# A change to a kernel

A Trainium2 kernel in Tile. Each change is traced through the code before it is run; then its result is given, and at the end why.

## The inputs

From the reference program:

~~~python
kernel_name = 'mk_gnn_preln_d1_gnn_r16_673c24'
~~~

The reference program's inputs, by name, type and shape:

~~~text
x: float32 [1024, 512]
src: int32 [16384]
dst: int32 [16384]
L0_gnn_cond: float32 [16, 256, 512]
L0_gnn_bn_w: float32 [512]
L0_gnn_bn_b: float32 [512]
L0_gnn_gcn_in_w: float32 [512, 512]
L0_gnn_gcn_in_b: float32 [512]
L0_gnn_gcn_out_w: float32 [512, 512]
L0_gnn_gcn_out_b: float32 [512]
L0_gnn_Wq: float32 [4, 512, 512]
L0_gnn_Wk: float32 [4, 512, 512]
L0_gnn_Wv: float32 [4, 512, 512]
L0_gnn_Wo: float32 [4, 512, 512]
L0_gnn_ln2_w: float32 [4, 512]
L0_gnn_ln2_b: float32 [4, 512]
L0_gnn_ln3_w: float32 [4, 512]
L0_gnn_ln3_b: float32 [4, 512]
L0_gnn_geglu_w: float32 [4, 512, 4096]
L0_gnn_geglu_b: float32 [4, 4096]
L0_gnn_ffo_w: float32 [4, 2048, 512]
L0_gnn_ffo_b: float32 [4, 512]
~~~

## The kernel

This version passes the check below. Parts that the changes do not touch are left out, as marked.

~~~python
from contextlib import ExitStack, contextmanager, nullcontext
from itertools import islice
import concourse.bass as bass
import concourse.tile as tile
from concourse import mybir
from concourse.masks import make_identity
from concourse._compat import with_exitstack
F32 = mybir.dt.float32
F16 = mybir.dt.float16
BF16 = mybir.dt.bfloat16
F32R = mybir.dt.float32r
I32 = mybir.dt.int32
# ... lines 13 to 48 left out
):
# ... lines 50 to 54 left out
    L = Wq.shape[0]
# ... lines 56 to 58 left out
    NB = N // P
    KC = D // P
# ... lines 61 to 68 left out
    slots = ctx.enter_context(tc.tile_pool(name="slots", bufs=35))
# ... lines 70 to 74 left out
    psum = ctx.enter_context(tc.tile_pool(name="psum", bufs=8, space=bass.MemoryType.PSUM))
    @contextmanager
    def waiting_for(ins, engine):
        traced = nc.cur_bb.bb.instructions
        n = len(traced)
        yield
        for i in traced[n:]:
            if i.engine == engine:
                tc.add_manual_dep(i, ins.ins.name, mybir.DependencyInfo(
                    mybir.DependencyClass.Sync, mybir.DependencyReason.DATA))
# ... lines 85 to 88 left out
        before = next((i for i in reversed(traced) if i.engine == engine), None)
# ... lines 90 to 97 left out
    def behind_traced(*engines):
        traced = nc.cur_bb.bb.instructions
        n = len(traced)
        last = {e: next(i for i in reversed(traced) if i.engine == e) for e in engines}
        yield
        for i in traced[n:]:
            if i.engine in last:
                tc.add_manual_dep(i, last[i.engine].name, mybir.DependencyInfo(
                    mybir.DependencyClass.NoSync, mybir.DependencyReason.DATA))
    def bank(name):
        return psum.tile([P, 512], F32, tag="bank", name=name)
# ... lines 109 to 111 left out
        return slots.tile([P, 2, 512], F32, tag="slot", name=name)
    def slots_of(n, name):
        return [slot(f"{name}_{i}") for i in range(n)]
    def load_w(w2d, name):
        w = slots_of(2, name)
        for i in range(2):
            load_w.last = nc.sync.dma_start(
# ... lines 119 to 131 left out
    def rsqrt(var, name, eps=0.0):
        k = var.shape[1]
        def t(n, dtype=F32):
            return small.tile([P, k], dtype, tag=f"rs_{n}{k}", name=f"{n}_{name}",
                              bufs=4 if k == 1 or n == "y" else 2)
        v = t("v")
        rsqrt.first = nc.vector.tensor_scalar(v, var, float(eps), None, OP.add)
        y = t("y")
        nc.vector.tensor_scalar(y.bitcast(I32), v.bitcast(I32), -0.5, RSQRT_SEED, OP.mult, OP.add)
        for third in (True, False):
            a, b, y2 = t("a"), t("b"), t("y")
            nc.vector.scalar_tensor_tensor(a, y, -0.5, v, OP.mult, OP.mult)
            if third:
                nc.vector.scalar_tensor_tensor(b, a, CUBIC, y, OP.mult, OP.mult)
                c = t("c")
                nc.vector.scalar_tensor_tensor(c, b, 2.5 / CUBIC, b, OP.add, OP.mult)
                nc.vector.scalar_tensor_tensor(y2, c, 1.875, y, OP.add, OP.mult)
            else:
                nc.vector.tensor_tensor(b, a, y, OP.mult)
                rsqrt.last = nc.vector.scalar_tensor_tensor(y2, b, 1.5, y, OP.add, OP.mult)
            y = y2
        return y
# ... lines 154 to 158 left out
    def deviations(mv, name):
        return rsqrt(mv.rearrange("p (n c) -> p n c", c=2)[:, :, 1], name, EPS)
# ... lines 161 to 167 left out
    def scaled(xts, mv, rstd, name, to=None):
        xns = []
        for i, xt in enumerate(xts):
            xn = to[i] if to else t512(f"xn_{name}_{i}")
            scaled.last = nc.vector.tensor_scalar(xn, xt, mv[:, 2 * i:2 * i + 1],
# ... lines 173 to 177 left out
    def transposed(t, name, each=lambda ins: ins):
        pt = bank(f"tr_{name}")
        for k in range(4):
            transposed.last = each(nc.tensor.transpose(pt[:, k * P:(k + 1) * P],
# ... lines 182 to 205 left out
    def turn_cond(g, by=(0, 1), each=lambda ins: ins):
        t = slots_of(2, f"ct_0_{g}")
        for i, ctile in enumerate(raw_conds.pop(g)):
            pt = four(transposed(ctile, f"cond_{g}_{i}", each))
            for k in range(2):
# ... lines 211 to 213 left out
                else:
                    nc.scalar.copy(to, of)
        raw_x[0, g] = t
    raw_conds, raw_x = {}, {}
# ... lines 218 to 254 left out
    def right_parts(x, name, room=None):
        parts = [slots_of(len(x), f"{n}_{name}") for n in ("bh", "bl", "bs")]
        for i, (h, l, s, x) in enumerate(zip(*parts, x)):
            nc.scalar.mul(twelve_bits(h), x, INWARD / TINY)
            for k in range(2):
# ... lines 260 to 266 left out
                else:
                    right_parts.last = nc.vector.scalar_tensor_tensor(
                        twelve_bits(s)[:, k, :], hk, -TINY, lk, OP.mult, OP.add)
        return parts
    def split_cond(g, behind=None):
        if g < NG:
            conds[g] = [[], [], []]
            for i, x in enumerate(raw_x.pop((0, g))):
                with tc.issue_after(behind.ins) if behind and i else nullcontext():
# ... lines 276 to 279 left out
    def plain(to, left, c, right, of=range(KC)):
        for k in of:
            nc.tensor.matmul(to, left[k // 2][:, k % 2, c * P:(c + 1) * P],
                             right[k // 2][:, k % 2, :], start=k == 0, stop=k == KC - 1)
    class Twelve:
# ... lines 285 to 296 left out
        def begin(self):
            self.bank = bank(self.name)
            self.multiply(0, True, False)
            self.multiply(1, False, True)
            nc.scalar.mul(self.bank, self.bank, 1.0 + TINY)
        def end(self):
# ... lines 303 to 305 left out
            else:
                nc.scalar.copy(self.to(), self.bank)
    def staggered(units, beside):
        for i, u in enumerate(units):
            u.begin()
# ... lines 311 to 332 left out
    gp = graph.enter_context(tc.tile_pool(name="graph", bufs=1))
# ... lines 334 to 341 left out
    raw_wk = load_w(Wk[0], "wk_0")
    fetch_cond(1)
    w_in = load_w(gcn_in_w, "w_in")
    raw_wv = load_w(Wv[0], "wv_0")
# ... lines 346 to 353 left out
    at = 0
# ... lines 355 to 375 left out
    first = gp.tile([P, 2], F32, name="first")
    nc.vector.scalar_tensor_tensor(first[:, 0:1], tid, float(STEP), side[:, 0:1], OP.mult,
                                   OP.subtract)
    nc.vector.scalar_tensor_tensor(first[:, 0:1], first[:, 0:1], 0.0, win[:, 1:2], OP.max, OP.min)
    nc.vector.tensor_tensor(first[:, 1:2], first[:, 0:1], win[:, 0:1], OP.add)
# ... lines 381 to 390 left out
    nc.vector.tensor_scalar(edges_f[:, 1, :], edges_f[:, 1, :], first[:, 0:1], None, OP.subtract)
# ... lines 392 to 395 left out
    nc.vector.tensor_tensor(outside[:, 0:1], ends[:, 0:1], first[:, 0:1], OP.is_lt)
    outside_last = nc.vector.tensor_tensor(outside[:, 1:2], ends[:, 1:2], first[:, 1:2], OP.is_ge)
# ... lines 398 to 407 left out
    nc.scalar.copy(edges_t, pe[:, :2 * P].rearrange("p (a b) -> p a b", a=2))
# ... lines 409 to 415 left out
    nc.scalar.copy(cols, pc[:, :n_cols])
    nc.scalar.copy(gcols, pg[:, :P])
    ids_made = nc.scalar.copy(ids, ids_f)
    (_, load_act, load_pe, load_dve, _), (unsorted,) = nc.values_load_multi_w_load_instructions(total_out, min_val=0,
                                                                   max_val=2 * P)
    with tc.issue_after(load_pe.ins), tc.issue_after(load_act.ins):
        turn_cond(0, (0, 0))
    cond_turned = transposed.last
    h0T = [slots_of(2, f"h0T{i}") for i in range(2)]
    with tc.issue_after(outside_last.ins):
        mean, root = moments(xb, "x", x_mean.rearrange("p a b -> p (a b)"))
    with tc.issue_after(numbered.ins):
        nc.gpsimd.tensor_copy(x_root, root)
    for nb, xn in enumerate(scaled(xb, mean, root, "x", xb)):
        with tc.issue_after(cond_turned.ins):
            pt = transposed(xn, f"x{nb}")
        c0 = (nb % 4) * P
        for k in range(2):
            with tc.issue_after(ids_made.ins):
# ... lines 435 to 443 left out
    brs = rsqrt(bmv[:, :, 1], "bn", EPS)
# ... lines 445 to 481 left out
    pdeg = bank("deg")
    HALF = P // 2
    def degrees(d, of, part):
# ... lines 485 to 488 left out
        degrees.last = nc.tensor.matmul(pdeg[:, d:d + 1], of_d, ones, start=True, stop=True,
                                        skip_group_check=True)
    def low_hot(t, name):
        hot = gp.tile([P, P], BF16, tag="low", name=name, bufs=5)
        nc.vector.tensor_scalar(hot, ids[:, :P], low_t[:, t:t + 1], None, OP.is_equal)
        return hot
    def low_hots(t, n):
        off = gp.tile([P, n, P], BF16, tag="off", name=f"off_{t}", bufs=2)
        for i in range(n):
            nc.scalar.activation(off[:, i, :], ids[:, :P], AF.Abs, bias=minus_low[:, t + i:t + i + 1])
        nc.scalar.activation(off, off, AF.Relu, bias=1.0, scale=-1.0)
        return [off[:, i, :] for i in range(n)]
    acc, counted, lows = {}, {}, {}
    def touched(t):
        f = first_of[t]
        return range(f // HALF, (f + win_of[t] - 1) // HALF + 1)
    def count(t):
        if t % 8 == 0:
            lows.update(zip(range(t + 4, t + 8), low_hots(t + 4, 4)))
        low = lows.pop(t) if t in lows else low_hot(t, f"lo_{t}")
        of_t = gp.tile([P, NB * WIN], BF16, tag="hot", name=f"hot_{t}", bufs=10)[:, :NB * win_of[t]]
        nc.vector.tensor_scalar(of_t, ids[:, :NB * win_of[t]], key_t[:, t:t + 1], None, OP.is_equal)
        hot = of_t.rearrange("p (s n) -> p s n", s=NB)
        for j in touched(t):
            begun = j in acc
            if not begun:
                acc[j] = bank(f"cs_{j}")
            done = t + 1 == ET or j not in touched(t + 1)
            n0, n1 = max(first_of[t], j * HALF), min(first_of[t] + win_of[t], (j + 1) * HALF)
            to = acc[j].rearrange("p (s n) -> p s n", n=HALF)
            if done:
                nc.tensor.matmul(to[:, j // 2, :], ident_16,
                                 ident_16[:, j % 2 * HALF:(j % 2 + 1) * HALF],
                                 start=False, stop=False, skip_group_check=True)
            nc.tensor.matmul(to[:, :, n0 - j * HALF:n1 - j * HALF],
                             low, hot[:, :, n0 - first_of[t]:n1 - first_of[t]],
                             start=not begun, stop=done, skip_group_check=True)
            if done:
                nc.scalar.copy(counts[j // 2][:, :, j % 2 * HALF:(j % 2 + 1) * HALF], to)
                counted[j] = t
        for j, when in list(counted.items()):
            if t - when >= 8:
                if j % 2:
                    degrees(j // 2, C[j // 2], t512(f"part_{j // 2}"))
                del counted[j]
    def count_any():
        pe = bank("edges_any")
        for i, of in enumerate((edges_f[:, 2, :], high)):
            nc.tensor.transpose(pe[:, i * P:(i + 1) * P], of, ident)
        both = hall[:, 0, :2 * ET].rearrange("p (a t) -> p a t", a=2)
        nc.vector.tensor_copy(both, pe[:, :2 * P].rearrange("p (a b) -> p a b", a=2))
        masks = by_sources(hall[:, 1:3, :])
        for s in range(NB):
            nc.vector.tensor_scalar(masks[:, s, :], both[:, 1, :], float(s), None, OP.is_equal)
        for quarter in range(4):
            of = [bank(f"ca_{quarter}_{s}") for s in range(4)]
            n0 = quarter * 2 * P
            for t in range(ET):
                low = low_hot(t, f"la_{quarter}_{t}")
                for s in range(NB):
                    hot = gp.tile([P, 2 * P], BF16, tag="hot", name=f"ha_{quarter}_{t}_{s}",
                                  bufs=10)
                    nc.vector.tensor_scalar(hot, ids[:, n0:n0 + 2 * P], both[:, 0, t:t + 1],
                                            masks[:, s, t:t + 1], OP.is_equal, OP.mult)
                    c0 = s % 2 * 2 * P
                    nc.tensor.matmul(of[s // 2][:, c0:c0 + 2 * P], low, hot,
                                     start=(t == 0 and s % 2 == 0),
                                     stop=(t == ET - 1 and s % 2 == 1), skip_group_check=True)
            for q in range(2):
                d = 2 * quarter + q
                c0 = (d % 2 * 2 + q) * P
                nc.tensor.matmul(of[d // 2][:, c0:c0 + P], ident_16, ident_16,
                                 start=False, stop=True, skip_group_check=True)
            whole = [hall[:, 3:5, :], hall[:, 5:7, :]]
            for s in range(4):
                for i in range(2):
                    for q in range(2):
                        nc.scalar.copy(by_sources(whole[q])[:, 2 * s + i, :],
                                       of[s][:, (2 * i + q) * P:(2 * i + q + 1) * P])
            for q in range(2):
                d = 2 * quarter + q
                degrees(d, whole[q], hall[:, 7, :])
                nc.scalar.copy(C[d].bitcast(F32R), whole[q])
                nc.vector.tensor_tensor(whole[q], whole[q], C[d], OP.subtract)
                nc.sync.dma_start(left_dram[d].rearrange("p (a b) -> p a b", a=2), whole[q])
        root = rsqrt(pdeg[:, :NB], "deg_any")
        begin_h()
        add_left(sums, hs_in, h, root, "in")
    def begin_h():
        nc.sync.dma_start(hall, bass.AP(tensor=gcn_in_b.tensor, offset=gcn_in_b.offset,
                                        ap=[[0, P], [0, NB], [1, D]]))
    def add_left(left, rows, to, root, name):
        for d in range(NB):
            nc.sync.dma_start(left.rearrange("p a b -> p (a b)"), left_dram[d])
            pl = bank(f"left_{name}_{d}")
            for s in range(NB):
                of = by_sources(left)[:, s, :]
                nc.vector.tensor_scalar(of, of, root[:, s:s + 1], None, OP.mult)
                nc.tensor.matmul(pl, of, rows[s], start=(s == 0), stop=(s == NB - 1))
            nc.vector.scalar_tensor_tensor(to[d], pl, root[:, d:d + 1], to[d], OP.mult, OP.add)
    begin_h()
    hs_in = rows_of("hs_in")
    steps = (step for nb in range(NB)
             for step in project_steps(nb, h0T, w_in, "in",
                                       lambda nb, ph: nc.scalar.copy(hs_in[nb], ph)))
    turn_cond(1, (0, 0))
    begun = {n: slots_of(2, f"{n}_begun") for n in ("k0", "v0", "k1")}
    def begin(n, c, left, right):
        a = bank(f"begun_{n}_{c}")
        plain(a, left, c, right)
        nc.scalar.copy(begun[n][c // 2][:, c % 2, :], a)
    with tc.issue_after(shifted_last.ins):
        for c in range(2):
            begin("k0", c, raw_wk, raw_x[0, 0])
    with ExitStack() as behind:
        for begun_by in (scaled_last, shifted_last):
            behind.enter_context(tc.issue_after(begun_by.ins))
        for t in range(ET):
            if t % (ET // (NB * KC)) == 0:
                next(steps)
            count(t)
# ... lines 610 to 628 stand in the diff
        for ds in [(0, 1), *((d,) for d in range(2, NB))]:
            pa = [bank(f"agg_{name}_{d}") for d in ds]
            for s in range(NB):
                for d, to in zip(ds, pa):
                    for i, part in enumerate(parts):
                        nc.tensor.matmul(to, counts[d][:, s, :], part[s],
                                         start=(s == 0 and i == 0),
                                         stop=(s == NB - 1 and i == 1))
            for d, to in zip(ds, pa):
                emit(d, to)
    def aggregate_turned(pa, counts, parts, sources, half, stop):
        for k in range(KC):
            for s in sources:
                for i, part in enumerate(parts):
                    nc.tensor.matmul(pa[k], part[s][:, k * P:(k + 1) * P],
                                     counts[s][:, half * 512:(half + 1) * 512],
                                     start=s == 0 and i == 0,
                                     stop=stop and s == sources[-1] and i == 1,
                                     skip_group_check=True)
            yield k
    def add_left_turned(left, rows, pas):
        for d in range(NB):
            nc.sync.dma_start(left.rearrange("p a b -> p (a b)"), left_dram[d])
            c0 = d % 4 * P
            for k in range(KC):
                for part in rows:
                    for s in range(NB):
                        nc.tensor.matmul(pas[d // 4][k][:, c0:c0 + P],
                                         part[s][:, k * P:(k + 1) * P], by_sources(left)[:, s, :],
                                         start=False, stop=False, skip_group_check=True)
    graph.close()
    parts_pool = graph.enter_context(tc.tile_pool(name="parts", bufs=NB))
    high_rows = [parts_pool.tile([P, 512], F32, tag="high", name=f"high_{nb}") for nb in range(NB)]
    parts_in = of_twelve_bits(high_rows), of_twelve_bits(rows_of("hs_low"))
    for nb in range(NB):
        own, hi = hs_in[nb], high_rows[nb]
        if nb == NB - 1:
            nc.scalar.mul(own, own, root[:, nb:nb + 1])
            nc.scalar.copy(parts_in[0][nb], own)
            last_low = nc.gpsimd.tensor_tensor(parts_in[1][nb], own, hi, OP.subtract)
        else:
            nc.scalar.mul(parts_in[0][nb], own, root[:, nb:nb + 1])
            nc.vector.scalar_tensor_tensor(parts_in[1][nb], own, root[:, nb:nb + 1], hi,
                                           OP.mult, OP.subtract)
    nc.gpsimd.tensor_copy(dinv, root)
    def into_h(d, pa):
        nc.vector.scalar_tensor_tensor(h[d], pa, root[:, d:d + 1], h[d], OP.mult, OP.add)
    def acc_tile(name):
        return accs.tile([P, 512], F32, tag="acc", name=name)
    def turn(xn, to_halves, c0, wcol, bcol, name, by=(0, 1), each=lambda ins: ins):
        pt = transposed(xn, name, each)
        for k in range(KC):
            to = to_halves[k // 2][:, k % 2, c0:c0 + P]
            of = pt[:, k * P:(k + 1) * P]
            w, b = cols[:, wcol + k:wcol + k + 1], cols[:, bcol + k:bcol + k + 1]
            if by[k % 2]:
                nc.vector.tensor_scalar(to, of, w, b, OP.mult, OP.add)
            else:
                nc.scalar.activation(to, of, AF.Identity, bias=b, scale=w)
    def scores(l, g, qT, kT):
        c0 = (g % 4) * P
        probs = {}
        banks = [bank(f"sc_{l}_{g}_{u}") for u in range(4)]
        for c2 in range(2):
            for a in range(2):
                for j in range(2):
                    pj = slice(j * DH, (j + 1) * DH)
                    for b in range(2):
                        pin(nc.tensor.matmul(
                            banks[2 * c2 + j][b * NPG:(b + 1) * NPG, a * M:(a + 1) * M],
                            qT[g // 4][c2][pj, a, c0 + b * NPG:c0 + (b + 1) * NPG],
                            kT[c2][pj, a, b * M:(b + 1) * M], start=True, stop=True))
        nmax = {}
        def largest(u):
            if u < 4:
                nmax[u] = small.tile([P, 2], F32, tag="nmax", name=f"nmax_{l}_{g}_{u}")
                nc.vector.tensor_reduce(nmax[u], banks[u].rearrange("p (a m) -> p a m", a=2),
                                        AX.X, OP.max, negate=True)
        largest(0)
        largest(1)
        for u in range(4):
# ... lines 710 to 719 left out
            for a in range(2):
                scores.last = nc.vector.tensor_scalar(pr3[:, a, :], pr3[:, a, :], inv[:, a:a + 1],
# ... lines 722 to 724 left out
    def mix(l, g, probs, v, hooks, each=pin):
# ... lines 726 to 740 left out
        for c2 in range(2):
            pTs = []
            for j in range(2):
# ... lines 744 to 748 left out
                else:
                    nc.scalar.copy(pT, pt)
# ... lines 751 to 757 left out
        mix.last = nc.scalar.mul(twelve_bits(high), po, INWARD * TINY)
        def rest():
            nc.vector.scalar_tensor_tensor(twelve_bits(low), high, -1.0 / TINY, po, OP.mult, OP.add)
            mix.last = nc.vector.tensor_tensor(twelve_bits(third), high, low, OP.subtract)
            return parts
        return rest
    def attn_out(l, g, left, right, each=lambda ins: ins):
# ... lines 765 to 776 left out
    def out_parts(l, wo):
# ... lines 778 to 785 left out
        for k in range(2):
# ... lines 787 to 789 left out
            for i in range(2):
                out_parts.last = nc.vector.scalar_tensor_tensor(
# ... lines 792 to 801 left out
    def staged(l):
# ... lines 803 to 847 left out
        for j in range(KC):
            flow = split(j, fetch(j))
            for _ in range(2 if j < PLAIN else 4):
                yield
                with behind_traced(mybir.EngineType.DVE, mybir.EngineType.Activation):
# ... lines 853 to 911 left out
    def split_left(x, h, l, s, t):
# ... lines 913 to 916 left out
        for at in range(0, x.shape[-1], 512):
            h_at, l_at, s_at = (t[:, at:min(at + 512, x.shape[-1])] for t in (h, l, s.bitcast(F32R)))
            split_left.last = pin(t.tensor_tensor(s_at, h_at, l_at, OP.subtract))
            yield split_left.last
    def columns_of(t):
        return t.rearrange("p (b k c) -> p b k c", k=2, c=P)
    class Chunk:
# ... lines 924 to 935 left out
        def sums(self):
            a, b, last = (columns_of(x) for x in self.x)
            for to, x, y, op in ((a[:, 3], a[:, 2], b[:, 1], OP.add),
                                 (a[:, 2], a[:, 0], a[:, 2], OP.subtract),
                                 (a[:, 1], a[:, 3], a[:, 0], OP.subtract),
                                 (last[:, 0], b[:, 0], a[:, 1], OP.subtract)):
                pin(nc.gpsimd.tensor_tensor(to, x, y, op))
        def split_steps(self, low, t):
            if low:
                last = three_halves(f"gs2_{self.n}")
                all_to = [[t512(f"g{n}b_{self.n}") for n in "hls"],
                          [last[:, i * M:(i + 1) * M] for i in range(3)]]
# ... lines 948 to 970 left out
        def begin(self, i):
            to = self.banks[i] = bank(f"g{i}_{self.n}")
            self.multiply(i, 0, to, True, False)
            self.multiply(i, 1, to, False, True)
            return to
        def scale(self, i):
            to = self.begin(i)
            pin(nc.scalar.mul(to, to, 1.0 + TINY))
        def scale_onto(self, i, term):
            to = self.banks.get(i)
            if to is None:
                to = self.begin(i)
# ... lines 983 to 993 left out
        def end_first(self):
            self.s1 = acc_tile(f"gs1_{self.n}")
            pin(nc.scalar.copy(self.s1, self.end(0)))
        def steps(self, sum_next, begun=False):
# ... lines 998 to 1000 left out
            if not begun:
# ... lines 1002 to 1005 left out
            if not begun:
# ... lines 1007 to 1018 left out
            if begun:
                self.begin(2)
# ... lines 1021 to 1163 left out
    def scale_first(half, root):
        blocks = range(4 * half, 4 * half + 4)
        xns.update(zip(blocks, scaled([h[nb] for nb in blocks], mv_first[half], root,
                                      f"ln2_0_{4 * half}")))
        scale_first.last = scaled.last
    def scaled_by_act(blocks, mv, root, name):
        n = len(blocks)
        less = small.tile([P, 4], F32, tag="less", name=f"less_{name}", bufs=2)[:, :n]
        scaled_by_act.last = nc.vector.scalar_tensor_tensor(less, mv.rearrange("p (n c) -> p n c", c=2)[:, :, 0], -1.0,
                                       root, OP.mult, OP.mult)
        def scale(*which):
            for i in which or range(n):
                nb = blocks[i]
                xns[nb] = t512(f"xn_{name}_{nb}")
                nc.scalar.activation(xns[nb], h[nb], AF.Identity, bias=less[:, i:i + 1],
                                     scale=root[:, i:i + 1])
# ... lines 1180 to 1191 left out
    def turn_first(l, blocks, by=((0, 1),)):
# ... lines 1193 to 1198 left out
    wk = right_parts(raw_wk, "wk_0")
    split_cond(0)
    wv = right_parts(raw_wv, "wv_0")
# ... lines 1202 to 1209 left out
        for to, of in zip(again, c_dram):
# ... lines 1211 to 1240 left out
    with tc.issue_after(load_w.last.ins):
        for d in range(NB):
            nc.sync.dma_start(c_dram[:, :, d, :].rearrange("s p n -> p s n"), by_sources(C[d]))
    again = dinv_row = w_out = raw_wv = None
    for l in range(L):
# ... lines 1246 to 1250 left out
        else:
            root = deviations(mv_first[1], "ln2_0_4")
            for i in range(2):
                wq.high(i)
                with waiting_for(rsqrt.last, mybir.EngineType.Pool):
                    wq.rest(i)
            kTs[0], vs[0], kTs[1] = (begun[n] for n in ("k0", "v0", "k1"))
            units = keys(0, 0, wk, 2) + values(0, 0, wv, 1)
        def turn_some():
            nonlocal lnT, first_rows
            if l:
                lnT = [slots_of(2, f"ln2T_{l}_{i}") for i in range(2)]
                with in_order(mybir.EngineType.DVE):
# ... lines 1264 to 1270 left out
        def split_first(i):
            first_rows.high(i)
            with in_order(mybir.EngineType.DVE):
# ... lines 1274 to 1276 left out
        def turn_more(*blocks):
            with in_order(mybir.EngineType.DVE) if l else nullcontext():
# ... lines 1279 to 1282 left out
        def finish_more(i):
            with in_order(mybir.EngineType.DVE):
                more_rows.low(i)
                more_rows.third(i)
        def split_wq(i):
            wq.high(i)
            with in_order(mybir.EngineType.DVE):
# ... lines 1290 to 1292 left out
        if l:
            with in_order(mybir.EngineType.Activation):
                first = to_scale.pop()
                staggered(units, {0: lambda: split_wq(0), 1: lambda: first(0, 1),
                                  2: lambda: first(2, 3), 3: lambda: split_wq(1), 4: turn_some,
# ... lines 1298 to 1305 left out
        else:
            with in_order(mybir.EngineType.Activation), in_order(mybir.EngineType.DVE):
                staggered(units, {2: turn_some, 3: lambda: split_first(0),
                                  4: lambda: (split_first(1), first_rows.third(0),
                                              first_rows.third(1), scale_first(1, root))})
# ... lines 1311 to 1329 left out
        def ln3_norm(*blocks, behind=None):
            with tc.issue_after(behind.ins) if behind else nullcontext():
# ... lines 1332 to 1335 left out
        def ln3_turn(nb, by=(0, 1), each=lambda ins: ins):
# ... lines 1337 to 1354 left out
        def fetch_x(nb):
            if not fetched:
                fetched["bias"] = three_halves(f"bias_out_{l}")[:, :D]
                with waiting_for(scores.last, mybir.EngineType.SP):
# ... lines 1359 to 1369 left out
        def add_bias(t, *blocks):
            if not ffb:
                with waiting_for(scores.last, mybir.EngineType.SP):
# ... lines 1373 to 1376 left out
        def scale_kept():
            root = deviations(mv_kept, f"ln3_{l}_0")
            scaled_by_act(range(4), mv_kept, root, f"ln3_{l}")()
# ... lines 1380 to 1383 left out
        for g in range(NG - 2):
# ... lines 1385 to 1391 left out
            for i, u in enumerate(k):
                u.begin()
# ... lines 1394 to 1407 left out
            oT = mix(l, g, probs, vs.pop(g), (k[-1].end, v[0].begin))
            probs = scores(l, g + 1, qT, kTs.pop(g + 1))
            with tc.issue_after(scores.last.ins):
                oT = oT()
            if g in (1, 2):
                with tc.issue_after(scores.last.ins), \
                        waiting_for(scores.last, mybir.EngineType.Activation):
                    base_of(2 * l + g - 1)
            if l == 0:
                fetch_cond(g + 3)
                split_cond(g + 2, None if g else scores.last)
            v[1].begin()
# ... lines 1420 to 1422 left out
            v[2].begin()
# ... lines 1424 to 1429 left out
            v[3].begin()
# ... lines 1431 to 1444 left out
        last = l == L - 1
# ... lines 1446 to 1460 left out
        def split_right(i, x, at=None, pool=False):
# ... lines 1462 to 1490 left out
        with in_order(mybir.EngineType.DVE):
            k = keys(l, g + 1, wk)
            k[0].begin()
# ... lines 1494 to 1497 left out
            k[1].begin()
            ln3_turn(2, (1, 1), pin)
            ln3_turn(3, (0, 0), pin)
            k[2].begin()
            k[0].end()
            ln3_norm(g - 2, g - 1)
            k[3].begin()
# ... lines 1505 to 1507 left out
            oT = mix(l, g, probs, vs.pop(g), (
                k[-1].end, lambda: split_early(0), v[0].begin,
# ... lines 1510 to 1514 left out
            v[1].begin()
            v[0].end()
            ln3_turn(g - 2, (1, 1), pin)
            v[2].begin()
            v[1].end()
            ln3_turn(g - 1, (0, 0), pin)
            v[3].begin()
# ... lines 1522 to 1529 left out
        with in_order(mybir.EngineType.DVE):
# ... lines 1531 to 1540 left out
            units[0].begin()
# ... lines 1542 to 1549 left out
            units[1].begin()
# ... lines 1551 to 1553 left out
            units[2].begin()
            units[1].end()
            units[3].begin()
# ... lines 1557 to 1562 left out
            ready[0].begin(1)
# ... lines 1564 to 1595 left out
        units[0].begin()
        ready[0].end_first()
        fill(3)
        units[1].begin()
# ... lines 1600 to 1602 left out
        units[2].begin()
        units[1].end()
        fill(1)
        units[3].begin()
# ... lines 1607 to 1613 left out
        def split_rest(short, behind=None):
            long = begin_split(0, False)
            next(long, None)
            with waiting_for(behind or split_left.low, mybir.EngineType.Pool):
# ... lines 1618 to 1622 left out
        before, short = None, iter(())
        for r in range(R):
            f = Gated(l, r) if r else f_first
            for c in range(0 if r else PLAIN, KC):
# ... lines 1627 to 1649 left out
                if the_last:
                    with in_order(mybir.EngineType.Activation), in_order(mybir.EngineType.DVE), \
                            in_order(mybir.EngineType.Pool):
                        output.split(0, nc.gpsimd, lambda: split_rest(short, left_parts.low))
                    output.fetch(1)
                for step in range(3):
# ... lines 1656 to 1661 left out
                    if step == 2 and not before:
                        with in_order(mybir.EngineType.DVE):
                            add_bias(nc.vector, NG - 2, NG - 1)
                    if step == 1 and not before:
# ... lines 1666 to 1668 left out
                        with tc.issue_after(ready[-1].loaded.ins):
# ... lines 1670 to 1682 left out
        if last:
# ... lines 1684 to 1697 left out
        else:
            half = range(4), range(4, 8)
            wk, wv = [[], [], []], [[], [], []]
            def fetch_next():
                nonlocal raw_wk
                raw_wk = load_w(Wk[l + 1], f"wk_{l + 1}")
            def fetch_values():
                nonlocal raw_wv
                raw_wv = load_w(Wv[l + 1], f"wv_{l + 1}")
# ... lines 1707 to 1715 left out
            beside = {8: lambda: (fetch_next(), take_moments(l + 1, half[0], 0, 2)),
                      9: lambda: split_of(wk, raw_wk, "wk", 0),
                      10: lambda: split_of(wk, raw_wk, "wk", 1),
# ... lines 1719 to 1721 left out
                      14: lambda: split_of(wv, raw_wv, "wv", 0)}
        with in_order(mybir.EngineType.DVE):
# ... lines 1724 to 1731 left out
            if not last:
                split_of(wv, raw_wv, "wv", 1)
# ... lines 1734 to 1757 left out
        of, at = turned[nb // 4], slice(nb % 4 * P, (nb % 4 + 1) * P)
# ... lines 1759 to 1799 left out
~~~

## The check

Each version is built for the chip and then run in the instruction-level simulator with its race detector on. The run must end, and the outputs must be finite and agree with the reference within bounds. A version can fail by a data race, a semaphore race, a deadlock, NaN or inf, wrong values, a read of memory that it has not written, or a refusal by the build. The simulator fills memory that was never written with NaN and refuses most reads of bytes that still belong to an earlier tile. Tile gives a tile its slot at its first write; tiles of one tag take their slots in the order in which the code first writes them, while other ready work may be reordered; a deadlock over slots is found when the kernel is built. The race detector takes semaphore waits and drains, with what follows from them, as order. Queue order serves between TensorE's matmuls and transposes, except in the row-tile case below; on another engine it does not order a compute instruction's write after an earlier compute instruction's read, whatever the distance. It also counts as data races, when nothing orders them, two engines on one PSUM bank and 32-partition quadrant, reads included; two matmuls from different row tiles of one tiling mode into one bank and quadrant; and two Pool instructions in which different Q7 cores both read or both write the same 16 partitions, the cores being counted from each operand's start partition. A wait on an engine's compute instruction covers its earlier compute instructions. Most reads of SBUF or PSUM bytes last written under another tensor's name are refused, padding included.

## Change 1, to the kernel above

~~~diff
--- before.py
+++ after.py
@@ -610,19 +610,17 @@
         for _ in steps:
             pass
         first_v = bank("begun_v0")
-        plain(first_v, raw_x[0, 0], 0, raw_wv, range(2))
+        plain(first_v, raw_x[0, 0], 0, raw_wv, range(3))
         with tc.issue_after(load_dve.ins):
             for j in counted:
                 if j % 2:
                     degrees(j // 2, C[j // 2], t512(f"part_{j // 2}"))
-        with tc.issue_after(degrees.last.ins):
-            plain(first_v, raw_x[0, 0], 0, raw_wv, range(2, KC))
-        nc.scalar.copy(begun["v0"][0][:, 0, :], first_v)
     with tc.If(unsorted > 0):
         count_any()
     root = rsqrt(pdeg[:, :NB], "deg")
-    with waiting_for(rsqrt.first, mybir.EngineType.PE):
-        begin("k1", 0, raw_wk, raw_x[0, 1])
+    plain(first_v, raw_x[0, 0], 0, raw_wv, range(3, KC))
+    begin("k1", 0, raw_wk, raw_x[0, 1])
+    nc.scalar.copy(begun["v0"][0][:, 0, :], first_v)
     def of_twelve_bits(rows):
         return [t.bitcast(F32R) for t in rows]
     def aggregate(parts, name, emit):
~~~

### Trace

1. Inventory by hunk.
   - `plain(first_v, raw_x[0, 0], 0, raw_wv, range(2))` becomes `range(3)`: one more fp32 matmul into the bank `begun_v0` before the degree loop.
   - The block under `tc.issue_after(degrees.last.ins)` with `range(2, KC)`, and the copy into `begun["v0"][0][:, 0, :]`, leave the place before `tc.If`.
   - After `root = rsqrt(pdeg...)`, `plain(..., range(3, KC))` is added. `begin("k1", 0, ...)` loses `waiting_for(rsqrt.first, PE)`, and the scalar copy of `first_v` comes last.
   - Touched: tag "bank" (8 buffers), tag "slot" (35 buffers), the PSUM group of `first_v`.

2. Are the chunks still covered once each? `KC = D // P`. `bank` is 512 columns wide and weights are two slots of `[P, 2, 512]`, so `D` is 512 and `KC` is 4. Before the `If`, k = 0, 1, 2 run: k=0 has `start=True`, and k=1 and k=2 have both flags false. After it, k=3 runs with `start=False`, `stop=True`. Operands are `left[k // 2][:, k % 2, 0:128]` and `right[k // 2][:, k % 2, :]`; for k=2 that is index 1, half 0, and for k=3 index 1, half 1. All four are covered, in the old order, so the sum matches the old one.

3. Can another matmul clear the written bits of `first_v` between k=2 and k=3? The Trainium skill's PSUM page says a first matmul clears bits over its own 2 KiB bank in the quadrants it writes, and only there. `degrees` writes `pdeg[:, d:d + 1]` with `start=True`, in the bank `deg`. `count_any` starts groups in `edges_any`, in `ca_{quarter}_{s}` and, through `add_left`, in `left_in_{d}`. Each comes from `bank(...)`, a full `[P, 512]` fp32 tile, and `first_v` is not released until its copy is done. No bank is shared, so the partial sum survives either branch.

4. Does holding `first_v` across the `If` exhaust the eight banks? Held inside: `pdeg` and `first_v`, leaving six. Quarter 0 takes `edges_any` early (released after `tensor_copy(both, ...)`) and four `ca_0_*` banks: six or seven in all. Quarter 1 first writes `ca_1_0`; spare banks serve two of its four, and the others need `ca_0_*` banks, which the scalar copies into `whole` release. Those copies depend on quarter 0's matmuls, earlier in the code. Quarter 3 repeats this. `add_left` uses one bank per d, freed by its `scalar_tensor_tensor`. No release inside the `If` needs the later matmul or copy of `first_v`, so there is no cycle. The `acc` banks finish with their scalar copies before the branch.

5. Slots: formerly `begun["v0"][0]` had its first write before the `If`. Now `begin("k1", ...)` writes `begun["k1"][0]` first and `begun["v0"][0]` follows. Could the swap block? Both are taken back to back by scalar copies, both live until the l = 0 units, and the number held afterwards is the old one. Neither copy waits for the other's release, but tiles of one tag take their slots in the order of their first writes, so the copy of `first_v` now comes behind the first write of `begun["k1"][0]`. Inside the `If` one slot fewer is held.

6. The removed `waiting_for(rsqrt.first, PE)`: did it carry a needed order? `begin("k1")` writes its own bank and reads `raw_wk` and `raw_x[0, 1]`; `rsqrt.first` reads `pdeg`. The banks differ unless `begun_k1_0` reuses a freed one, and then the slot's release orders it. `pdeg` is still live for the `rsqrt` read, so the matmul cannot land there. Tile derives the data edges from tile accesses; the removed edge was extra. The removed `issue_after(degrees.last.ins)` was a same-queue PE placement and carried no data.

7. Are the operands still alive after the `If`? `raw_wv` is read later by `right_parts(raw_wv, "wv_0")`, `raw_wk` by `right_parts(raw_wk, "wk_0")`, and `raw_x[0, 0]` is popped in `split_cond(0)`, also later. So k=3 reads bytes that are owned and written. `turn_cond(1, (0, 0))` stands well above `begin("k1")`.

8. Does the reader of `begun["v0"]` see finished data? The copy follows the k=3 matmul on `first_v`, a tracked PE-to-ScalarE dependence, and `kTs[0], vs[0], kTs[1] = ...` comes in the layer loop, afterwards. An fp32 PSUM read by ScalarE is legal. Whether the builder objects to a group left open over a conditional is not printed; `pdeg` already spans the same `If`, though with closed groups, so only the open flag is new.

9. Weighing: the riskiest new access is the k=3 matmul accumulating onto `first_v` after the conditional. It is closed by `bank` giving `first_v` its own full bank, held until `nc.scalar.copy(begun["v0"][0][:, 0, :], first_v)`. No race, cycle or changed value was found; the forecast is a pass.

Verdict before the run: it passes the check (chance of passing: 88 in 100).

### Result

The version deadlocked.

~~~text
DeadlockException: Deadlock detected!
Tile edges_any_1308 (needed by I-1307, BassTileConditionalBlock from kernel.py::618) is waiting for a slot of tag 'bank' of pool 'psum' (bufs=8); only 2 of that tag's slots are held (by begun_v0_1298, deg_419), but this control-flow block can't start until as many are free as its body uses.
If the tiles on a line above must be live at the same time, raise bufs= for their tag or give some of them another tag.
  line 1794, in kernel: with _tile.TileContext(nc) as tc:
~~~

## Why change 1 failed

Another version passed the same check. Against the failing version:

~~~diff
--- before.py
+++ after.py
@@ -571,7 +571,7 @@
                 nc.scalar.copy(C[d].bitcast(F32R), whole[q])
                 nc.vector.tensor_tensor(whole[q], whole[q], C[d], OP.subtract)
                 nc.sync.dma_start(left_dram[d].rearrange("p (a b) -> p a b", a=2), whole[q])
-        root = rsqrt(pdeg[:, :NB], "deg_any")
+        nc.vector.tensor_copy(root, rsqrt(pdeg[:, :NB], "deg_any"))
         begin_h()
         add_left(sums, hs_in, h, root, "in")
     def begin_h():
@@ -615,12 +615,13 @@
             for j in counted:
                 if j % 2:
                     degrees(j // 2, C[j // 2], t512(f"part_{j // 2}"))
+        with tc.issue_after(degrees.last.ins):
+            plain(first_v, raw_x[0, 0], 0, raw_wv, range(3, KC))
+        nc.scalar.copy(begun["v0"][0][:, 0, :], first_v)
+    root = rsqrt(pdeg[:, :NB], "deg")
     with tc.If(unsorted > 0):
         count_any()
-    root = rsqrt(pdeg[:, :NB], "deg")
-    plain(first_v, raw_x[0, 0], 0, raw_wv, range(3, KC))
     begin("k1", 0, raw_wk, raw_x[0, 1])
-    nc.scalar.copy(begun["v0"][0][:, 0, :], first_v)
     def of_twelve_bits(rows):
         return [t.bitcast(F32R) for t in rows]
     def aggregate(parts, name, emit):
~~~

The rule comes from the message: a control-flow block "can't start until as many are free as its body uses", counted for tag `bank` (bufs=8). `first_v` is first written before `tc.If(unsorted > 0)`, but its last matmul, `plain(first_v, raw_x[0, 0], 0, raw_wv, range(3, KC))`, and its last reader, `nc.scalar.copy(begun["v0"][0][:, 0, :], first_v)`, now follow the block. The message shows `begun_v0` held at block entry beside `deg`, leaving 8 - 2 = 6 banks.

The body of `count_any()` must need more than six. With `deg` alone held, seven are free, and both passing versions start the block so; the need is therefore likely seven (the message does not print it). `deg` cannot be given up either, since `degrees` writes `pdeg` inside the body.

In the original kernel the copy stood before the `If`, which released the bank. The second hunk of the repair puts the k=3 matmul and the copy back there, and that cures the cycle. Moving `root = rsqrt(pdeg[:, :NB], "deg")` ahead of the block frees no bank, as `pdeg` is still used in the body.

On a chip. The build stops while the instructions are being ordered, so no program exists and nothing reaches a chip.

The trace in hindsight. Step 4 went wrong: "No release inside the `If` needs the later matmul or copy of `first_v`, so there is no cycle." It counted eight banks, two held and six left correctly, then assumed that the body could start on six and reuse banks quarter by quarter as copies release them. It never asked what must be free before the block starts, or whether the copy of `first_v` could still run ahead of the block to free its bank.

The printed code showed the warning: `count_any` allocates `edges_any`, four `ca_{quarter}_{s}` banks per quarter and the `left_in_{d}` banks, and the change newly carries a second bank over the `If` where the passing kernel carried only `deg`. Step 8 noted that `pdeg` already spans the `If` and treated only the open accumulation flag as new; the extra held bank was new too. Step 9 repeated the claim of no cycle. Exactly how many banks the body needs is not printed.

To carry over. When a change moves the last use of a tile past a `tc.If`, count the slots of its tag held at block entry and compare what is left with the number that the block needs free before it starts, not with the fewest on which its body could get by. That number is not the count of `bank` calls: the passing versions run the body's many banks by reuse on the seven left beside `deg`.
